# A change to a kernel

A Trainium2 kernel in raw Bass. Each change is traced through the code before it is run; then its result is given, and at the end why.

## The inputs

From the reference program:

~~~python
kernel_name = 'mk_cond_seq_d2_seqx_r2_06de17'
~~~

The reference program's inputs, by name, type and shape:

~~~text
x: float32 [8, 512, 512]
cond_2048: float32 [8, 1024]
mask_BxSx1_fk1: float32 [8, 512, 1]
L0_cond_ln_w: float32 [512]
L0_cond_ln_b: float32 [512]
L0_cond_Wq: float32 [512, 512]
L0_cond_bq: float32 [512]
L0_cond_Wk: float32 [512, 512]
L0_cond_bk: float32 [512]
L0_cond_Wv: float32 [512, 512]
L0_cond_bv: float32 [512]
L0_cond_W_emb: float32 [1024, 1024]
L0_cond_b_emb: float32 [1024]
L0_cond_ln2_w: float32 [512]
L0_cond_ln2_b: float32 [512]
L0_cond_W_out: float32 [512, 512]
L0_cond_b_out: float32 [512]
L1_cond_ln_g: float32 [512]
L1_cond_ln_b: float32 [512]
L1_cond_ada_w: float32 [1536, 1024]
L1_cond_ada_b: float32 [1536]
L1_cond_in_proj_w: float32 [2048, 512]
L1_cond_conv_w: float32 [1024, 4]
L1_cond_conv_b: float32 [1024]
L1_cond_x_proj_w: float32 [96, 1024]
L1_cond_dt_proj_w: float32 [1024, 64]
L1_cond_dt_proj_b: float32 [1024]
L1_cond_A_log: float32 [1024, 16]
L1_cond_D_param: float32 [1024]
L1_cond_out_proj_w: float32 [512, 1024]
~~~

## The kernel

This version passes the check below. Parts that the changes do not touch are left out, as marked.

~~~python
from contextlib import ExitStack
import concourse.bass as bass
from concourse import mybir
F32 = mybir.dt.float32
ALU = mybir.AluOpType
ACT = mybir.ActivationFunctionType
AX = mybir.AxisListType
P = 128
EPS = 1e-5
MASK_BIAS = 1e6
def build(nc, d):
    B, T, D = d["x"].shape
    TT, DT = T // P, D // P
    H = 8
    DH = D // H
    PAIRS = H // 2
    KC = d["cond"].shape[1]
    DI = d["w_out2"].shape[0]
    CT = DI // P
    N = 16
    R = 64
    XP = R + 2 * N
    NU = 2
    UN = N // NU
    NG = 4
    GN = N // NG
    WR = 4
    UB = CT * UN
    assert (TT, DT, CT, XP) == (4, 4, 8, 96)
    col, at = {}, 0
# ... lines 31 to 33 left out
        col[name] = at
        at += n
    NCOL = at
    assert NCOL == d["cols"].shape[1]
    ctx = ExitStack()
    with ctx:
        def sb(name, n):
            return ctx.enter_context(nc.sbuf_tensor(name, [P, n], F32))
        def sem(name):
            return ctx.enter_context(nc.semaphore(name))
        cols = sb("cols", NCOL)
# ... lines 45 to 54 left out
        stats = sb("stats", TT * 6)
        mv = sb("mv", TT * 2)
# ... lines 57 to 64 left out
        mv3 = sb("mv3", TT * 2)
        rstd3 = sb("rstd3", TT)
        nmr3 = sb("nmr3", TT)
# ... lines 68 to 81 left out
        TD = TT * D
        ARENA = 37888
        arena = sb("arena", ARENA)
        def views(*sizes):
            out, o = [], 0
            for n in sizes:
                out.append(arena[:, o:o + n])
                o += n
            assert o <= ARENA, o
            return out
# ... lines 92 to 99 left out
        xn, xr, xh, ek, q_sb, v_sb, y_sb = (tiled(a, TT) for a in (a_xn, a_xr, a_xh, a_ek, a_q, a_v, a_y))
        xnT, ekT, eqT, sT, xhT = (tiled(a, DT) for a in (a_xnT, a_ekT, a_eqT, a_sT, a_xhT))
# ... lines 102 to 114 left out
        bankA = ctx.enter_context(nc.psum_tensor("bankA", [P, 4, 512], F32))
        bankB = ctx.enter_context(nc.psum_tensor("bankB", [P, 4, 512], F32))
# ... lines 117 to 119 left out
        S = {n: sem(n) for n in (
# ... lines 121 to 132 left out
        STEPS = [["D1", "Z1", "O0"], ["D2", "O1", "O2"], ["D3", "Z2", "O3", "I0"], ["D4", "I1", "I2", "Z3", "I3"],
                 ["D5", "I4", "I5", "Z4", "I6"], ["D6", "I7", "Z5"], ["D7", "Z6", "P"], ["D8", "Z7", "Z8"]]
        assert STEPS[-1][-1] == f"Z{CT}"
        PRODUCTS = {"D": 1, "Z": DT, "O": CT, "I": DT, "P": CT}
        def has(name, first, last):
            return not (first and name[0] == "O") and not (last and (name[0] in "IP" or name[1:] == str(CT)))
        def batch_jobs(first, last):
            return [n for step in STEPS for n in step if has(n, first, last)]
        def spread(c, first, last):
            seq = []
            for n in STEPS[c]:
                if has(n, first, last):
                    seq += [(n, k) for k in range(PRODUCTS[n[0]])]
            share = max(len(seq), 3 * UN // 2)
            return [[x for n, x in enumerate(seq) if n * UN // share == k] for k in range(UN)]
        def read_at(late, kinds, first, last):
            out = [[] for _ in range(UB)]
            for c in range(CT):
                for e, part in enumerate(spread(c, first, last)):
                    for name, k in part:
                        if k == PRODUCTS[name[0]] - 1 and name[0] in kinds and name != f"Z{CT}":
                            out[min(c * UN + e + late, UB - 1)].append(name)
            return out
        DVE_AHEAD, ACT_AHEAD, POOL_AHEAD = 3, 4, 3
        JOBS_A_BATCH = len(batch_jobs(False, False))
# ... lines 158 to 169 left out
        def job(copy, it, name):
            n = number[copy, name]
            k = n // 2
            return n % 2, (it * JOBS_A_BATCH + k if copy in ("odd", "even") else k)
        def job_before(copy, it):
            n = number[copy, "D1"] - 1
            k = n // 2
            return n % 2, (it * JOBS_A_BATCH + k if copy in ("odd", "even") else k)
        COPIES_LOOP = [("odd", 1), ("even", 2)]
        def l0_iterations(eng, body):
            body(0, False, True, True)
            body(1, True, True, True)
            with eng.Fori(2, B - 1) as i:
                body(i, True, True, True)
            body(B - 1, True, True, False)
            body(B, True, False, False)
        def l1_iterations(eng, body):
            body("first", 0, 0, 0, True, False)
            with eng.Fori(0, B // 2 - 1) as it:
                for copy, off in COPIES_LOOP:
                    body(copy, it, it * 2 + off, off % 2, False, False)
            body("last", 0, B - 1, (B - 1) % 2, False, True)
        def started(b):
            return not (isinstance(b, int) and b == 0)
        BY_LAST_USE = (1, 2, 3, 0)
        def second(b):
            return isinstance(b, int) and b == 1
        block = ctx.enter_context(nc.Block())
        @block.sync
        def _(sp_):
            sp_.dma_start(cols[:, :], d["cols"]).then_inc(S["cols_in"], 16)
            sp_.dma_start(xn, d["x"][0].rearrange("(t p) n -> p t n", p=P)).then_inc(S["x_in"], 16)
            for w, name, s in ((wk, "wk", "wk_in"), (wq, "wq", "wq_in"), (wv, "wv", "wv_in")):
                sp_.dma_start(w, d[name].rearrange("(k p) n -> p k n", p=P)).then_inc(S[s], 16)
# ... lines 204 to 210 left out
            def second_weights():
                sp_.wait_ge(S["gate_row"], 1)
                sp_.dma_start(d["gate_d"], gate_sb[0:B, :]).then_inc(S["gate_stored"], 16)
                sp_.dma_start(w_in, d["w_in"].rearrange("(k p) n -> p k n", p=P)).then_inc(S["w2_in"], 16)
                sp_.dma_start(w_out2, d["w_out2"].rearrange("(k p) n -> p k n", p=P)).then_inc(S["w2_in"], 16)
                sp_.dma_start(w_xp, d["w_xp"].rearrange("(k p) n -> p k n", p=P)).then_inc(S["w2_in"], 16)
                sp_.dma_start(w_dt, d["w_dt"]).then_inc(S["w2_in"], 16)
            def l0(i, prev, cur_, nxt):
                if cur_:
                    if started(i):
                        sp_.wait_ge(S["kb_done"], DT * i)
                        sp_.sem_inc(S["sync_passed"], 1)
                    sp_.dma_start(maskrow, d["mask"][bass.ds(i, 1), :].to_broadcast([P, T])).then_inc(S["mask_in"], 16)
                if prev:
                    if second(i):
                        sp_.wait_ge(S["emb_mm"], 1)
                    else:
                        sp_.wait_ge(S["x1_stored"], 16 * (i - 1))
                        sp_.sem_inc(S["sync_passed"], 1)
                        sp_.wait_ge(S["xh_done"], TT * (i - 1))
                        sp_.sem_inc(S["sync_passed"], 1)
                    sp_.dma_start(xr, d["x"][bass.ds(i - 1, 1), :, :].rearrange("a (t p) n -> p (a t) n", p=P)).then_inc(S["xr_in"], 16)
                if cur_ and not nxt:
                    sp_.wait_ge(S["v_mm"], TT * B)
                    sp_.wait_ge(S["xh_stored"], 16)
                    load_xm(0, 0)
                if nxt:
                    sp_.wait_ge(S["xnT_mm"], DT * (i + 1))
                    sp_.sem_inc(S["sync_passed"], 1)
                    sp_.dma_start(xn, d["x"][bass.ds(i + 1, 1), :, :].rearrange("a (t p) n -> p (a t) n", p=P)).then_inc(S["x_in"], 16)
                if prev:
                    sp_.wait_ge(S["x1_done"], TT * i)
                    sp_.sem_inc(S["sync_passed"], 1)
                    sp_.dma_start(d["x1"][bass.ds(i - 1, 1), :, :].rearrange("a (t p) n -> p (a t) n", p=P), xr).then_inc(S["x1_stored"], 16)
                    sp_.wait_ge(S["xhT_sb"], DT * i)
                    sp_.sem_inc(S["sync_passed"], 1)
                    sp_.dma_start(d["xh"][bass.ds(i - 1, 1), :, :].rearrange("a (m p) t -> p (a m) t", p=P), xhT).then_inc(S["xh_stored"], 16)
                if not started(i):
                    second_weights()
            def load_xm(b, par):
                sp_.dma_start(xmT[par], d["xh"][bass.ds(b, 1), :, :].rearrange("a (m p) t -> p (a m) t", p=P)).then_inc(S["xm_in"], 16)
            def load_bc(b):
                sp_.wait_ge(S["xd_done"], b + 1)
                sp_.sem_inc(S["sync_passed"], 1)
                sp_.dma_start(d["bc_d"], xd[R:XP, :]).then_inc(S["bcd_stored"], 16)
                sp_.wait_ge(S["bcd_stored"], 16 * (b + 1))
                sp_.sem_inc(S["sync_passed"], 1)
# ... lines 258 to 261 left out
                        sp_.sem_inc(S["sync_passed"], 1)
# ... lines 263 to 265 left out
                        sp_.sem_inc(S["sync_passed"], 1)
                    sp_.dma_start(a_cb[:, g * GN * T:(g + 1) * GN * T], rows[:, (N + g * GN) * T:(N + (g + 1) * GN) * T].to_broadcast([P, GN * T])).then_inc(c_in[g], 16)
            def outputs(b):
                rows = lambda name, t: d[name][bass.ds(b, 1), t * P:(t + 1) * P, :].rearrange("a p n -> p (a n)")
                if started(b):
                    sp_.wait_ge(S["o_scaled"], TT * b)
                    sp_.sem_inc(S["sync_passed"], 1)
                sp_.dma_start(gate_bc, d["gate_d"][bass.ds(b, 1), :].to_broadcast([P, D])).then_inc(S["gbc_in"], 16)
                for t in range(TT + 1):
                    if t < TT:
                        if t >= 2 or started(b):
                            sp_.wait_ge(out_stored[t % 2], 16 * (2 * b + t // 2))
                            sp_.sem_inc(S["sync_passed"], 1)
# ... lines 279 to 281 left out
                        sp_.sem_inc(S["sync_passed"], 1)
# ... lines 283 to 288 left out
            def l1(copy, it, b, par, first, last):
                if not last:
                    if not first:
                        sp_.wait_ge(S["reduced"], UB * b)
                        sp_.sem_inc(S["sync_passed"], 1)
                    load_xm(b + 1, 1 - par)
                if not first:
                    outputs(b - 1)
                if not last:
                    load_bc(b + 1)
# ... lines 299 to 303 left out
        def _(pe):
            def transposes(out, blocks):
                for k, blk in enumerate(blocks):
                    mm = pe.transpose(out[:, k * P:(k + 1) * P], blk, ident[:, :])
                return mm
            def product(out, lhs, rhs, kt):
                for k in range(kt):
                    mm = pe.matmul(out, lhs(k), rhs(k), start=(k == 0), stop=(k == kt - 1))
                return mm
            def conditions():
                pe.wait_ge(S["cond_act"], 1)
                pe.wait_ge(S["wemb_in"], 16)
                pe.wait_ge(S["xnT_sb"], DT)
                cv = cond[:, :].rearrange("p (k b) -> p k b", k=KC)
                for m in range(2 * DT):
                    mm = product(bankA[:, 1, m * B:(m + 1) * B], lambda k: w_emb[:, k, m * P:(m + 1) * P], lambda k: cv[:, k, :], KC)
                mm.then_inc(S["emb_mm"], 1)
                pe.wait_ge(S["wada_in"], 16)
                for m in range(2 * DT):
                    product(bankA[:, 2, m * B:(m + 1) * B], lambda k: w_ada[:, k, m * P:(m + 1) * P], lambda k: cv[:, k, :], KC)
                product(bankA[0:B, 3, :], lambda k: cv[:, k, :], lambda k: w_ada[:, k, 2 * D:3 * D], KC).then_inc(S["ada_mm"], 1)
            def next_norm(i):
                pe.wait_ge(S["xh_done"], TT * i)
                for m in BY_LAST_USE:
                    if m == 0 and not (isinstance(i, int) and i == B):
                        pe.wait_ge(S["att_sb"], 2 * (i + 1))
                    transposes(bankA[:, m, :], [xh[:, t, m * P:(m + 1) * P] for t in range(TT)]).then_inc(S["xhT_mm"], 1)
            def l0(i, prev, cur_, nxt):
                begun = started(i)
                if cur_:
                    pe.wait_ge(S["xn_done"], TT * (i + 1))
                    for m in range(DT):
                        if begun:
                            pe.wait_ge(S["ek_sb"], TT * i)
                            pe.wait_ge(S["att_sb"], 2 * i)
                            if not second(i):
                                pe.wait_ge(S["xhT_sb"], DT * (i - 1))
                        transposes(bankA[:, m, :], [xn[:, t, m * P:(m + 1) * P] for t in range(TT)]).then_inc(S["xnT_mm"], 1)
                    pe.wait_ge(S["xnT_sb"], DT * (i + 1))
                    if not begun:
                        pe.wait_ge(S["wk_in"], 16)
                    for m in range(DT):
                        if begun:
                            pe.wait_ge(S["y_sb"], TT * (i - 1) + m + 1)
                        product(bankB[:, m, :], lambda k: wk[:, k, m * P:(m + 1) * P], lambda k: xnT[:, k, :], DT).then_inc(S["kT_mm"], 1)
                if prev:
                    if not cur_:
                        pe.wait_ge(S["w2_in"], 64)
                        pe.wait_ge(S["y_sb"], TT * i)
                        whole("pre", 0, 0, ["I0", "I1", "I2"])
                        pe.wait_ge(S["xhT_sb"], DT * (i - 1))
                    pe.wait_ge(S["yn_done"], TT * i)
                    for m in range(DT):
                        transposes(bankA[:, m, :], [y_sb[:, t, m * P:(m + 1) * P] for t in range(TT)]).then_inc(S["yT_mm"], 1)
                    if not cur_:
                        whole("pre", 0, 0, ["I3"])
                if cur_:
                    if not begun:
                        pe.wait_ge(S["wq_in"], 16)
                    for t in range(TT):
                        pe.wait_ge(S["kb_done"], DT * i + t + 1)
                        product(bankB[:, t, :], lambda k: xnT[:, k, t * P:(t + 1) * P], lambda k: wq[:, k, :], DT).then_inc(S["q_mm"], 1)
                if prev:
                    pe.wait_ge(S["sT_done"], DT * i)
                    for t in range(TT):
                        product(bankA[:, t, :], lambda k: sT[:, k, t * P:(t + 1) * P], lambda k: wo[:, k, :], DT).then_inc(S["wo_mm"], 1)
                if not cur_:
                    whole("pre", 0, 0, ["I4", "I5", "I6", "I7"])
# ... lines 372 to 376 left out
                for t in range(TT):
                    pe.wait_ge(S["q_biased"], TT * i + t + 1)
                    product(bankB[:, t, :], lambda k: xnT[:, k, t * P:(t + 1) * P], lambda k: wv[:, k, :], DT).then_inc(S["v_mm"], 1)
                pe.wait_ge(S["k_exp"], DT * (i + 1))
                for t in range(TT):
                    if prev:
                        pe.wait_ge(S["x1_done"], TT * (i - 1) + t + 1)
                    transposes(bankA[:, t, :], [ekT[:, m, t * P:(t + 1) * P] for m in range(DT)]).then_inc(S["ekt_mm"], 1)
                pe.wait_ge(S["q_exp"], TT * (i + 1))
                for m in range(DT):
                    pe.wait_ge(S["v_done"], TT * i + m + 1)
                    transposes(bankB[:, m, :], [q_sb[:, t, m * P:(m + 1) * P] for t in range(TT)]).then_inc(S["eqT_mm"], 1)
                pe.wait_ge(S["ek_sb"], TT * (i + 1))
                for h in range(PAIRS):
                    mm = product(bankA[:, 0, h * P:(h + 1) * P], lambda t: ek[:, t, h * P:(h + 1) * P],
                                 lambda t: v_sb[:, t, h * P:(h + 1) * P], TT)
                mm.then_inc(S["att_mm"], 1)
                if prev:
                    next_norm(i)
                pe.wait_ge(S["att_sb"], 2 * (i + 1))
                pe.wait_ge(S["eqT_sb"], DT * (i + 1))
                for t in range(TT):
                    for h in range(PAIRS):
                        mm = pe.matmul(bankB[:, t, h * P:(h + 1) * P], eqT[:, h, t * P:(t + 1) * P], att[:, h, :], start=True, stop=True)
                    mm.then_inc(S["y_mm"], 1)
                if not begun:
                    conditions_after(pe)
            def conditions_after(pe):
                conditions()
                pe.wait_ge(S["emb_col"], 1)
                pe.wait_ge(S["ada_col"], 1)
                pe.wait_ge(S["gate_row"], 1)
            def run(copy, it, b, par, name, ks):
                bank, before = job(copy, it, name)
                out = gbank[bank]
                kind, j = name[0], int(name[1:] or 0)
                nb, npar = (0, 0) if copy == "pre" else (b + 1, 1 - par)
                if ks[0] == 0:
                    if number[copy, name] >= 2:
                        pe.wait_ge(freed[bank], before)
                    if kind == "I" and j == 0:
                        pe.wait_ge(S["xmT_done"], DT * (nb + 1))
                    elif kind == "P":
                        pe.wait_ge(S["u_done"], CT * (nb + 1))
                    elif kind == "D" and j in (0, CT):
                        pe.wait_ge(S["xd_done"], nb + 1)
                    elif kind == "O" and j == 0:
                        pe.wait_ge(S["y_done"], CT * (b + 1 if copy == "post" else b))
                for k in ks:
                    ends = dict(start=(k == 0), stop=(k == PRODUCTS[kind] - 1))
                    if kind == "I":
                        mm = pe.matmul(out, w_in[:, k, j * P:(j + 1) * P], xmT[npar][:, k, :], **ends)
                    elif kind == "P":
                        mm = pe.matmul(out[0:XP, :], w_xp[:, k, :], uy[npar][:, k, :], **ends)
                    elif kind == "D":
                        c = j % CT
                        mm = pe.matmul(out, w_dt[:, c * P:(c + 1) * P], xd[0:R, :], **ends)
                    elif kind == "Z":
                        c = j % CT
                        zp = npar if copy == "pre" or j == CT else par
                        mm = pe.matmul(out, w_in[:, k, DI + c * P:DI + (c + 1) * P], xmT[zp][:, k, :], **ends)
                    else:
                        opar = par if copy == "post" else 1 - par
                        mm = pe.matmul(out, uy[opar][:, k, j * P:(j + 1) * P], w_out2[:, k, :], **ends)
                if ks[-1] == PRODUCTS[kind] - 1:
                    mm.then_inc(filled[bank], 1)
            def whole(copy, b, par, names):
                for name in names:
                    run(copy, 0, b, par, name, range(PRODUCTS[name[0]]))
# ... lines 446 to 454 left out
                            mm = pe.matmul(ybank, ident[:, :], work[:, (c * UN + k) % WR, n, :],
                                           start=(k == 0 and n == 0), stop=(k == UN - 1 and n == NU - 1))
                        mm.then_inc(S["reduced"], 1)
                        for name in dict.fromkeys(n for n, _ in parts[k]):
                            run(copy, it, b, par, name, [q for n, q in parts[k] if n == name])
            pe.wait_ge(S["ident_made"], 2)
            l0_iterations(pe, l0)
            whole("pre", 0, 0, ["P", "D0", "Z0"])
            l1_iterations(pe, l1)
            whole("post", B - 1, (B - 1) % 2, [f"O{t}" for t in range(TT)])
        @block.scalar
        def _(act):
            act.wait_ge(S["cols_in"], 16)
            act.activation(neg_a[:, :], cols[:, col["a_log"]:col["a_log"] + N * CT], ACT.Exp).then_inc(S["nega"], 1)
            def normalise0(i):
                act.wait_ge(S["ln_norm"], 4 * (i + 1))
                for t in range(TT):
                    act.activation(xn[:, t, :], xn[:, t, :], ACT.Identity, scale=rstd[:, t:t + 1], bias=nmr[:, t:t + 1]).then_inc(S["xn_done"], 1)
            def xh_out(i):
                for n, m in enumerate(BY_LAST_USE):
                    act.wait_ge(S["xhT_mm"], DT * (i - 1) + n + 1)
                    if n == 0 and not second(i):
                        act.wait_ge(S["xh_stored"], 16 * (i - 1))
                    act.activation(xhT[:, m, :], bankA[:, m, :], ACT.Identity).then_inc(S["xhT_sb"], 1)
            def l0(i, prev, cur_, nxt):
                if cur_:
                    for m in range(DT):
                        if started(i) and m == 0:
                            act.wait_ge(S["v_mm"], TT * i)
                        act.wait_ge(S["xnT_mm"], DT * i + m + 1)
                        act.activation(xnT[:, m, :], bankA[:, m, :], ACT.Identity, scale=cols[:, col["ln_w"] + m:col["ln_w"] + m + 1],
                                       bias=cols[:, col["ln_b"] + m:col["ln_b"] + m + 1]).then_inc(S["xnT_sb"], 1)
                    if not started(i):
                        act.wait_ge(S["cond_in"], 16)
                        act.activation(cond[:, :], cond[:, :], ACT.Silu).then_inc(S["cond_act"], 1)
                    for m in range(DT):
                        act.wait_ge(S["kmax_done"], DT * i + m + 1)
                        act.activation(ekT[:, m, :], ekT[:, m, :], ACT.Exp, bias=nkmax[:, m:m + 1], accum_out=ksum[:, m:m + 1]).then_inc(S["k_exp"], 1)
                if prev and not cur_:
                    conv_starts(range(3))
                if prev:
                    act.wait_ge(S["cur0_set"], 2 * i)
                    for m in range(DT):
                        act.wait_ge(S["yT_mm"], DT * (i - 1) + m + 1)
                        if m == 0 and not second(i):
                            act.wait_ge(S["wo_mm"], TT * (i - 1))
                        act.activation(sT[:, m, :], bankA[:, m, :], ACT.Silu, scale=cur[:, m:m + 1], bias=cur[:, DT + m:DT + m + 1]).then_inc(S["sT_done"], 1)
                if prev and not cur_:
                    for j in range(3):
                        conv_silu(0, 0, j)
                    conv_starts(range(3, CT))
                if cur_:
                    for t in range(TT):
                        act.wait_ge(S["q_shift"], TT * i + t + 1)
                        act.activation(q_sb[:, t, :], q_sb[:, t, :], ACT.Exp).then_inc(S["q_exp"], 1)
                if prev:
                    act.wait_ge(S["ln3_norm"], 4 * i)
                    for t in range(TT):
                        if not second(i):
                            act.wait_ge(S["xhT_mm"], DT * (i - 1))
                        act.activation(xh[:, t, :], xr[:, t, :], ACT.Identity, scale=rstd3[:, t:t + 1], bias=nmr3[:, t:t + 1]).then_inc(S["xh_done"], 1)
                if cur_:
                    for m in range(DT):
                        act.wait_ge(S["eqT_mm"], DT * i + m + 1)
                        act.activation(eqT[:, m, :], bankB[:, m, :], ACT.Identity).then_inc(S["eqT_sb"], 1)
                    if prev:
                        xh_out(i)
                    if nxt:
                        normalise0(i + 1)
                    else:
                        condition(0, 0)
                    act.wait_ge(S["ln2_norm"], 4 * (i + 1))
                    for t in range(TT):
                        act.activation(y_sb[:, t, :], y_sb[:, t, :], ACT.Identity, scale=rstd2[:, t:t + 1], bias=nmr2[:, t:t + 1]).then_inc(S["yn_done"], 1)
                else:
                    xh_out(i)
            def condition(b, par):
                act.wait_ge(S["cur1_set"], 2 * (b + 1))
                act.wait_ge(S["xm_in"], 16 * (b + 1))
                for m in range(DT):
                    act.activation(xmT[par][:, m, :], xmT[par][:, m, :], ACT.Identity, scale=cur[:, 3 * DT + m:3 * DT + m + 1],
                                   bias=cur[:, 4 * DT + m:4 * DT + m + 1]).then_inc(S["xmT_done"], 1)
            def conv_start(copy, it, name, b, npar):
                j = int(name[1])
                bank, before = job(copy, it, name)
                act.wait_ge(filled[bank], before + 1)
                act.activation(uy[npar][:, j, :], gbank[bank], ACT.Identity, scale=cols[:, col["conv_w"] + 4 * j + 3:col["conv_w"] + 4 * j + 4],
                               bias=cols[:, col["conv_b"] + j:col["conv_b"] + j + 1]).then_inc(S["conv_a"], 1)
            def conv_silu(b, npar, j):
                act.wait_ge(S["conv_tap"], 3 * (CT * b + j + 1))
                act.activation(uy[npar][:, j, :], uy[npar][:, j, :], ACT.Silu).then_inc(S["u_done"], 1)
            def evacuate_P(copy, it, b):
                bank, before = job(copy, it, "P")
                act.wait_ge(filled[bank], before + 1)
                if started(b):
                    act.wait_ge(S["bcd_stored"], 16 * b)
                act.activation(xd[0:XP, :], gbank[bank][0:XP, :], ACT.Identity).then_inc(S["xd_done"], 1)
                act.wait_ge(S["xd_done"], b + 1)
                act.sem_inc(freed[bank], 1)
            def softplus(copy, it, name, tile):
# ... lines 555 to 561 left out
                act.activation(dt[:, c % 2, :], gbank[bank], ACT.Relu, bias=bias)
                act.activation(sp, gbank[bank], ACT.Abs, bias=bias).then_inc(S["sp_step"], 1)
                act.wait_ge(S["sp_step"], 3 * tile + 1)
                act.sem_inc(freed[bank], 1)
                act.activation(sp, sp, ACT.Exp, scale=-1.0).then_inc(S["sp_step"], 1)
                act.wait_ge(S["sp_step"], 3 * tile + 2)
                act.activation(sp, sp, ACT.Ln, bias=1.0).then_inc(S["sp_step"], 1)
            def silu_z(bank, before, c, tile):
                act.wait_ge(filled[bank], before + 1)
                if not (isinstance(tile, int) and tile < 2):
                    act.wait_ge(S["y_done"], tile - 1)
                act.activation(sz[:, c % 2, :], gbank[bank], ACT.Silu).then_inc(S["sz_done"], 1)
                act.wait_ge(S["sz_done"], tile + 1)
                act.sem_inc(freed[bank], 1)
            def conv_starts(tiles):
                for j in tiles:
                    conv_start("pre", 0, f"I{j}", 0, 0)
            normalise0(0)
            l0_iterations(act, l0)
            for j in range(3, CT):
                conv_silu(0, 0, j)
            evacuate_P("pre", 0, 0)
            act.wait_ge(S["dA_zeroed"], 1)
            softplus("pre", 0, "D0", 0)
            def l1(copy, it, b, par, first, last):
# ... lines 587 to 621 left out
        def _(dve):
            def column(name, j):
                return cols[:, col[name] + j:col[name] + j + 1]
            def moments(src, st, m_v, s, before):
                for t in range(TT):
                    e = dve.bn_stats(st[:, 6 * t:6 * t + 6], src[:, t, :])
                e.then_inc(s, 1)
                dve.wait_ge(s, before + 1)
                dve.memset(spare[:, :], 0.0)
                for t in range(TT):
                    e = dve.bn_aggr(m_v[:, 2 * t:2 * t + 2], st[:, 6 * t:6 * t + 6])
                e.then_inc(s, 1)
# ... lines 634 to 638 left out
            def columns():
                v = embv[:, :].rearrange("p (m b) -> p m b", m=2 * DT)
                a = adav[:, :].rearrange("p (m b) -> p m b", m=2 * DT)
                def vec(name, n=DT):
                    return cols[:, col[name]:col[name] + n].rearrange("p (m a) -> p m a", a=1).to_broadcast([P, n, B])
                dve.wait_ge(S["emb_mm"], 1)
                dve.tensor_tensor(v, bankA[:, 1, 0:2 * DT * B].rearrange("p (m b) -> p m b", b=B), vec("b_emb", 2 * DT), ALU.add).then_inc(S["emb_col"], 1)
                dve.wait_ge(S["ada_mm"], 1)
                dve.tensor_tensor(a, bankA[:, 2, 0:2 * DT * B].rearrange("p (m b) -> p m b", b=B), vec("b_ada", 2 * DT), ALU.add).then_inc(S["ada_col"], 1)
                dve.wait_ge(S["gate_b_in"], 16)
                dve.tensor_tensor(gate_sb[0:B, :], bankA[0:B, 3, :], gate_b[0:B, :], ALU.add).then_inc(S["gate_row"], 1)
                dve.wait_ge(S["emb_col"], 1)
                dve.wait_ge(S["ada_col"], 1)
                by_batch = lambda x: x[:, :].rearrange("p (b m) -> p m b", b=B)
                for n, (out_scale, out_shift, scale, shift, w, b) in enumerate((
                        (scale0, shift0, v[:, 0:DT, :], v[:, DT:, :], "ln2_w", "ln2_b"),
                        (scale1, shift1, a[:, DT:, :], a[:, 0:DT, :], "g1", "b1"))):
                    dve.tensor_scalar(scale, scale, 1.0, None, ALU.add).then_inc(S["pre_step"], 1)
                    dve.wait_ge(S["pre_step"], 4 * n + 2)
                    dve.tensor_tensor(by_batch(out_scale), scale, vec(w), ALU.mult).then_inc(S["pre_step"], 1)
                    dve.tensor_tensor(by_batch(out_shift), scale, vec(b), ALU.mult).then_inc(S["pre_step"], 1)
                    dve.wait_ge(S["pre_step"], 4 * n + 4)
                    dve.tensor_tensor(by_batch(out_shift), by_batch(out_shift), shift, ALU.add).then_inc(S["pre_step"], 1)
                dve.wait_ge(S["pre_step"], 9)
            def heads(x):
                return x.rearrange("p (h e) -> p h e", h=H)
            def spread(x, n):
                return x.rearrange("p (h a) -> p h a", a=1).to_broadcast([P, H, n])
            def l0(i, prev, cur_, nxt):
                begun = started(i)
                if prev:
                    if not second(i):
                        dve.wait_ge(S["sT_done"], DT * (i - 1))
                    dve.tensor_copy(cur[:, 0:DT], scale0[:, bass.ds((i - 1) * DT, DT)]).then_inc(S["cur0_set"], 1)
                    dve.tensor_copy(cur[:, DT:2 * DT], shift0[:, bass.ds((i - 1) * DT, DT)]).then_inc(S["cur0_set"], 1)
                if cur_:
                    if begun:
                        dve.wait_ge(S["mbv_done"], i)
                    else:
                        dve.wait_ge(S["cols_in"], 16)
                    dve.tensor_copy(cur[:, 2 * DT:3 * DT], cols[:, bass.ds(i * TT + col["mask"], TT)]).then_inc(S["curm_set"], 1)
                    dve.wait_ge(S["mask_in"], 16 * (i + 1))
                    dve.tensor_scalar(maskrow, maskrow, 1.0, MASK_BIAS, ALU.subtract, ALU.mult).then_inc(S["maskb_done"], 1)
# ... lines 682 to 693 left out
                            dve.wait_ge(S["bc_in"], 48)
                            if begun:
                                dve.wait_ge(S["eqT_mm"], DT * i)
                        dve.tensor_tensor(q_sb[:, t, :], bankB[:, t, :], bq_bc, ALU.add).then_inc(S["q_biased"], 1)
                        dve.wait_ge(S["q_biased"], TT * i + t + 1)
                        dve.tensor_reduce(nqmax[:, t, :], heads(q_sb[:, t, :]), AX.X, ALU.max, negate=True).then_inc(S["q_max"], 1)
                if prev and not cur_:
                    for j in range(CT // 2):
                        taps("pre", 0, f"I{j}", 0, 0)
                if prev:
                    dve.wait_ge(S["xr_biased"], i)
                    for t in range(TT):
                        dve.wait_ge(S["wo_mm"], TT * (i - 1) + t + 1)
                        dve.tensor_tensor(xr[:, t, :], bankA[:, t, :], xr[:, t, :], ALU.add).then_inc(S["x1_done"], 1)
                    dve.wait_ge(S["x1_done"], TT * i)
                    moments(xr, stats3, mv3, S["ln3_step"], 2 * (i - 1))
# ... lines 710 to 714 left out
                for t in range(TT):
                    dve.wait_ge(S["v_mm"], TT * i + t + 1)
                    if t == 0:
                        dve.wait_ge(S["mbv_done"], i + 1)
# ... lines 719 to 722 left out
                for t in range(TT):
                    dve.wait_ge(S["ekt_mm"], TT * i + t + 1)
                    dve.tensor_copy(ek[:, t, :], bankA[:, t, :]).then_inc(S["ek_sb"], 1)
                for t in range(TT):
                    dve.wait_ge(S["q_exp"], TT * i + t + 1)
                    dve.tensor_reduce(qsum[:, t, :], heads(q_sb[:, t, :]), AX.X, ALU.add).then_inc(S["q_sum"], 1)
                dve.wait_ge(S["q_sum"], TT * (i + 1))
                dve.reciprocal(a_sm[:, 80:112], a_sm[:, 48:80]).then_inc(S["q_rec"], 1)
                if nxt:
                    dve.wait_ge(S["x_in"], 16 * (i + 2))
                    moments(xn, stats, mv, S["ln_step"], 2 * (i + 1))
                dve.wait_ge(S["att_mm"], i + 1)
                dve.wait_ge(S["k_rec"], i + 1)
                pa = bankA[:, 0, :].rearrange("p (h e) -> p h e", h=PAIRS)
                for s in range(2):
                    rows = slice(s * DH, (s + 1) * DH)
                    rk = rksum[rows, :].rearrange("p (h a) -> p h a", a=1).to_broadcast([DH, PAIRS, DH])
                    dve.tensor_tensor(att[rows, :, s * DH:(s + 1) * DH], pa[rows, :, s * DH:(s + 1) * DH], rk, ALU.mult).then_inc(S["att_sb"], 1)
                dve.wait_ge(S["q_rec"], i + 1)
                for t in range(TT):
# ... lines 743 to 749 left out
            def condition_columns(b):
                if started(b):
                    dve.wait_ge(S["xmT_done"], DT * b)
                dve.tensor_copy(cur[:, 3 * DT:4 * DT], scale1[:, bass.ds(b * DT, DT)]).then_inc(S["cur1_set"], 1)
                dve.tensor_copy(cur[:, 4 * DT:5 * DT], shift1[:, bass.ds(b * DT, DT)]).then_inc(S["cur1_set"], 1)
            def taps(copy, it, name, b, npar):
                j = int(name[1])
                bank, before = job(copy, it, name)
                dve.wait_ge(S["conv_a"], CT * b + j + 1)
                u = uy[npar][:, j, :]
                for s in range(1, 4):
                    dve.scalar_tensor_tensor(u[:, s:T], gbank[bank][:, 0:T - s], column("conv_w", 4 * j + 3 - s), u[:, s:T],
                                             ALU.mult, ALU.add).then_inc(S["conv_tap"], 1)
                    dve.wait_ge(S["conv_tap"], 3 * (CT * b + j) + s)
                dve.sem_inc(freed[bank], 1)
            def make_dtu(b, par, c):
                tile = CT * b + c
                dve.wait_ge(S["dt_done"], tile + 1)
                if c == 0:
                    dve.wait_ge(S["u_done"], CT * (b + 1))
                if c or started(b):
                    dve.wait_ge(S["bx_done"], tile * UN)
                dve.tensor_tensor(dtu, dt[:, c % 2, :], uy[par][:, c, :], ALU.mult).then_inc(S["dtu_done"], 1)
                dve.wait_ge(S["dtu_done"], tile + 1)
            def times_b(b, c, k, started_):
                u = UB * b + c * UN + k
                if started_:
                    dve.wait_ge(S["reduced"], u - WR + 1)
                if c == 0 and k % 2 == 0:
                    dve.wait_ge(b_in[k // 2], 16 * (b + 1))
                two = dtu.rearrange("p (a t) -> p a t", a=1).to_broadcast([P, NU, T])
                dve.tensor_tensor(work[:, (c * UN + k) % WR, :, :], two, b_bc[:, NU * k:NU * (k + 1), :], ALU.mult).then_inc(S["bx_done"], 1)
            def gate_y(b, par, c):
                dve.wait_ge(S["reduced"], UB * b + (c + 1) * UN)
                dve.scalar_tensor_tensor(uy[par][:, c, :], uy[par][:, c, :], column("d_par", c), ybank, ALU.mult, ALU.add).then_inc(S["y_raw"], 1)
            def output(copy, it, name, b):
                t = int(name[1])
                bank, before = job(copy, it, name)
                dve.wait_ge(filled[bank], before + 1)
                if t == 0:
                    dve.wait_ge(S["gbc_in"], 16 * (b + 1))
                n = TT * b + t
                if t or started(b):
                    dve.wait_ge(S["res_added"], n)
                dve.tensor_tensor(o_tmp, gbank[bank], gate_bc, ALU.mult).then_inc(S["o_scaled"], 1)
                dve.wait_ge(S["o_scaled"], n + 1)
                dve.sem_inc(freed[bank], 1)
# ... lines 797 to 835 left out
        def _(pool):
# ... lines 837 to 843 left out
            pool.wait_ge(S["half_made"], 3)
            def norm_factors(m_v, rs, nm, made, s, n):
                pairs = m_v[:, :].rearrange("p (t two) -> p t two", two=2)
                pool.wait_ge(made, 2 * (n + 1))
                pool.tensor_tensor(var_eps[:, :], pairs[:, :, 1], eps_col[:, :], ALU.add).then_inc(s, 1)
                pool.wait_ge(s, 4 * n + 1)
                pool.tensor_tensor(rs[:, :], var_eps[:, :], minus_half[:, :], ALU.pow).then_inc(s, 1)
                pool.wait_ge(s, 4 * n + 2)
                pool.tensor_tensor(nm[:, :], pairs[:, :, 0], rs[:, :], ALU.mult).then_inc(s, 1)
                pool.wait_ge(s, 4 * n + 3)
                pool.tensor_tensor(nm[:, :], zero_col[:, :], nm[:, :], ALU.subtract).then_inc(s, 1)
            norm_factors(mv, rstd, nmr, S["ln_step"], S["ln_norm"], 0)
            pool.wait_ge(S["bc_in"], 48)
            def l0(i, prev, cur_, nxt):
                if cur_:
                    pool.wait_ge(S["curm_set"], i + 1)
                    if started(i):
                        pool.wait_ge(S["att_mm"], i)
                    for t in range(TT):
                        e = pool.tensor_tensor(v_sb[:, t, :], bv_bc, cur[:, 2 * DT + t:2 * DT + t + 1].to_broadcast([P, D]), ALU.mult)
                    e.then_inc(S["mbv_done"], 1)
                if prev:
                    pool.wait_ge(S["xr_in"], 16 * i)
                    pool.tensor_tensor(xr, xr, bo_bc.rearrange("p (a n) -> p a n", a=1).to_broadcast([P, TT, D]), ALU.add).then_inc(S["xr_biased"], 1)
                if cur_:
                    for t in range(TT):
                        pool.wait_ge(S["q_max"], TT * i + t + 1)
                        q = q_sb[:, t, :].rearrange("p (h e) -> p h e", h=H)
                        m = nqmax[:, t, :].rearrange("p (h a) -> p h a", a=1).to_broadcast([P, H, DH])
                        pool.tensor_tensor(q, q, m, ALU.add).then_inc(S["q_shift"], 1)
                if prev:
                    norm_factors(mv3, rstd3, nmr3, S["ln3_step"], S["ln3_norm"], i - 1)
                if nxt:
                    norm_factors(mv, rstd, nmr, S["ln_step"], S["ln_norm"], i + 1)
                if cur_:
                    norm_factors(mv2, rstd2, nmr2, S["ln2_step"], S["ln2_norm"], i)
            l0_iterations(pool, l0)
            def add_dt(tile, c):
                pool.wait_ge(S["sp_step"], 3 * (tile + 1))
                pool.tensor_tensor(dt[:, c % 2, :], dt[:, c % 2, :], sp, ALU.add).then_inc(S["dt_done"], 1)
            def gate(b, par, c):
                tile = CT * b + c
                pool.wait_ge(S["y_raw"], tile + 1)
                pool.wait_ge(S["sz_done"], tile + 1)
                pool.tensor_tensor(uy[par][:, c, :], uy[par][:, c, :], sz[:, c % 2, :], ALU.mult).then_inc(S["y_done"], 1)
            def residual(b, t):
                pool.wait_ge(S["o_scaled"], TT * b + t + 1)
                pool.wait_ge(res_in[t % 2], 16 * (2 * b + t // 2 + 1))
                pool.tensor_tensor(res[:, t % 2, :], res[:, t % 2, :], o_tmp, ALU.add).then_inc(S["res_added"], 1)
# ... lines 893 to 917 left out
IN = ("x", "mask", "cond", "cols", "wk", "wq", "wv", "wo", "bq", "bv", "b_out", "w_emb", "w_ada", "gate_b",
      "w_in", "w_out2", "w_xp", "w_dt")
def kernel(**inputs):
# ... lines 921 to 924 left out
    L0, L1 = "L0_cond_", "L1_cond_"
    def col(v):
        return v.reshape(-1, 128).T
    def col2(w):
        return w.reshape(-1, 128, w.shape[1]).transpose(1, 0, 2).reshape(128, -1)
    B, T, D = a["x"].shape
    cols = np.concatenate([
        col(a[L0 + "ln_w"]), col(a[L0 + "ln_b"]), col(a[L0 + "bk"]), col(a[L0 + "b_emb"]), col(a[L0 + "ln2_w"]),
        col(a[L0 + "ln2_b"]), col(a[L1 + "ln_g"]), col(a[L1 + "ln_b"]), col(a[L1 + "ada_b"]), col2(a[L1 + "conv_w"]),
        col(a[L1 + "conv_b"]), col(a[L1 + "dt_proj_b"]), col2(a[L1 + "A_log"]), col(a[L1 + "D_param"]),
        col(a["mask_BxSx1_fk1"].reshape(-1))], axis=1)
# ... lines 936 to 945 left out
    for name in IN:
        arrays[name] = np.ascontiguousarray(arrays[name])
        d[name] = nc.dram_tensor("in_" + name, arrays[name].shape, F32, kind="ExternalInput").ap()
    d["out"] = nc.dram_tensor("out", (B, T, D), F32, kind="ExternalOutput").ap()
    d["x1"] = nc.dram_tensor("x1_d", (B, T, D), F32, kind="Internal").ap()
    d["xh"] = nc.dram_tensor("xh_d", (B, D, T), F32, kind="Internal").ap()
    d["bc_d"] = nc.dram_tensor("bc_d", (32, T), F32, kind="Internal").ap()
    d["gate_d"] = nc.dram_tensor("gate_d", (B, D), F32, kind="Internal").ap()
# ... lines 954 to 957 left out
~~~

## The check

Each version is built for the chip and then run in the instruction-level simulator with its race detector on. The run must end, and the outputs must be finite and agree with the reference within bounds. A version can fail by a data race, a semaphore race, a deadlock, NaN or inf, wrong values, a read of memory that it has not written, or a refusal by the build. The simulator fills memory that was never written with NaN and refuses most reads of bytes that still belong to an earlier tile.

## Change 1, to the kernel above

~~~diff
--- before.py
+++ after.py
@@ -216,6 +216,10 @@
                 sp_.dma_start(w_xp, d["w_xp"].rearrange("(k p) n -> p k n", p=P)).then_inc(S["w2_in"], 16)
                 sp_.dma_start(w_dt, d["w_dt"]).then_inc(S["w2_in"], 16)
             def l0(i, prev, cur_, nxt):
+                if nxt:
+                    sp_.wait_ge(S["xnT_mm"], DT * (i + 1))
+                    sp_.sem_inc(S["sync_passed"], 1)
+                    sp_.dma_start(xn, d["x"][bass.ds(i + 1, 1), :, :].rearrange("a (t p) n -> p (a t) n", p=P)).then_inc(S["x_in"], 16)
                 if cur_:
                     if started(i):
                         sp_.wait_ge(S["kb_done"], DT * i)
@@ -234,10 +238,6 @@
                     sp_.wait_ge(S["v_mm"], TT * B)
                     sp_.wait_ge(S["xh_stored"], 16)
                     load_xm(0, 0)
-                if nxt:
-                    sp_.wait_ge(S["xnT_mm"], DT * (i + 1))
-                    sp_.sem_inc(S["sync_passed"], 1)
-                    sp_.dma_start(xn, d["x"][bass.ds(i + 1, 1), :, :].rearrange("a (t p) n -> p (a t) n", p=P)).then_inc(S["x_in"], 16)
                 if prev:
                     sp_.wait_ge(S["x1_done"], TT * i)
                     sp_.sem_inc(S["sync_passed"], 1)
@@ -328,17 +328,14 @@
                     if m == 0 and not (isinstance(i, int) and i == B):
                         pe.wait_ge(S["att_sb"], 2 * (i + 1))
                     transposes(bankA[:, m, :], [xh[:, t, m * P:(m + 1) * P] for t in range(TT)]).then_inc(S["xhT_mm"], 1)
+            def transpose_x(i, n):
+                m = BY_LAST_USE[n]
+                if n == 0:
+                    pe.wait_ge(S["xn_done"], TT * (i + 1))
+                transposes(bankA[:, m, :], [xn[:, t, m * P:(m + 1) * P] for t in range(TT)]).then_inc(S["xnT_mm"], 1)
             def l0(i, prev, cur_, nxt):
                 begun = started(i)
                 if cur_:
-                    pe.wait_ge(S["xn_done"], TT * (i + 1))
-                    for m in range(DT):
-                        if begun:
-                            pe.wait_ge(S["ek_sb"], TT * i)
-                            pe.wait_ge(S["att_sb"], 2 * i)
-                            if not second(i):
-                                pe.wait_ge(S["xhT_sb"], DT * (i - 1))
-                        transposes(bankA[:, m, :], [xn[:, t, m * P:(m + 1) * P] for t in range(TT)]).then_inc(S["xnT_mm"], 1)
                     pe.wait_ge(S["xnT_sb"], DT * (i + 1))
                     if not begun:
                         pe.wait_ge(S["wk_in"], 16)
@@ -399,6 +396,10 @@
                     for h in range(PAIRS):
                         mm = pe.matmul(bankB[:, t, h * P:(h + 1) * P], eqT[:, h, t * P:(t + 1) * P], att[:, h, :], start=True, stop=True)
                     mm.then_inc(S["y_mm"], 1)
+                    if nxt:
+                        if prev:
+                            pe.wait_ge(S["xhT_sb"], DT * (i - 1) + t + 1)
+                        transpose_x(i + 1, t)
                 if not begun:
                     conditions_after(pe)
             def conditions_after(pe):
@@ -458,6 +459,8 @@
                         for name in dict.fromkeys(n for n, _ in parts[k]):
                             run(copy, it, b, par, name, [q for n, q in parts[k] if n == name])
             pe.wait_ge(S["ident_made"], 2)
+            for n in range(DT):
+                transpose_x(0, n)
             l0_iterations(pe, l0)
             whole("pre", 0, 0, ["P", "D0", "Z0"])
             l1_iterations(pe, l1)
@@ -470,6 +473,13 @@
                 act.wait_ge(S["ln_norm"], 4 * (i + 1))
                 for t in range(TT):
                     act.activation(xn[:, t, :], xn[:, t, :], ACT.Identity, scale=rstd[:, t:t + 1], bias=nmr[:, t:t + 1]).then_inc(S["xn_done"], 1)
+            def x_out(i):
+                if started(i):
+                    act.wait_ge(S["v_mm"], TT * i)
+                for n, m in enumerate(BY_LAST_USE):
+                    act.wait_ge(S["xnT_mm"], DT * i + n + 1)
+                    act.activation(xnT[:, m, :], bankA[:, m, :], ACT.Identity, scale=cols[:, col["ln_w"] + m:col["ln_w"] + m + 1],
+                                   bias=cols[:, col["ln_b"] + m:col["ln_b"] + m + 1]).then_inc(S["xnT_sb"], 1)
             def xh_out(i):
                 for n, m in enumerate(BY_LAST_USE):
                     act.wait_ge(S["xhT_mm"], DT * (i - 1) + n + 1)
@@ -478,12 +488,6 @@
                     act.activation(xhT[:, m, :], bankA[:, m, :], ACT.Identity).then_inc(S["xhT_sb"], 1)
             def l0(i, prev, cur_, nxt):
                 if cur_:
-                    for m in range(DT):
-                        if started(i) and m == 0:
-                            act.wait_ge(S["v_mm"], TT * i)
-                        act.wait_ge(S["xnT_mm"], DT * i + m + 1)
-                        act.activation(xnT[:, m, :], bankA[:, m, :], ACT.Identity, scale=cols[:, col["ln_w"] + m:col["ln_w"] + m + 1],
-                                       bias=cols[:, col["ln_b"] + m:col["ln_b"] + m + 1]).then_inc(S["xnT_sb"], 1)
                     if not started(i):
                         act.wait_ge(S["cond_in"], 16)
                         act.activation(cond[:, :], cond[:, :], ACT.Silu).then_inc(S["cond_act"], 1)
@@ -507,6 +511,8 @@
                     for t in range(TT):
                         act.wait_ge(S["q_shift"], TT * i + t + 1)
                         act.activation(q_sb[:, t, :], q_sb[:, t, :], ACT.Exp).then_inc(S["q_exp"], 1)
+                if nxt:
+                    normalise0(i + 1)
                 if prev:
                     act.wait_ge(S["ln3_norm"], 4 * i)
                     for t in range(TT):
@@ -520,7 +526,7 @@
                     if prev:
                         xh_out(i)
                     if nxt:
-                        normalise0(i + 1)
+                        x_out(i + 1)
                     else:
                         condition(0, 0)
                     act.wait_ge(S["ln2_norm"], 4 * (i + 1))
@@ -577,6 +583,7 @@
                 for j in tiles:
                     conv_start("pre", 0, f"I{j}", 0, 0)
             normalise0(0)
+            x_out(0)
             l0_iterations(act, l0)
             for j in range(3, CT):
                 conv_silu(0, 0, j)
@@ -697,6 +704,9 @@
                         dve.tensor_tensor(q_sb[:, t, :], bankB[:, t, :], bq_bc, ALU.add).then_inc(S["q_biased"], 1)
                         dve.wait_ge(S["q_biased"], TT * i + t + 1)
                         dve.tensor_reduce(nqmax[:, t, :], heads(q_sb[:, t, :]), AX.X, ALU.max, negate=True).then_inc(S["q_max"], 1)
+                if nxt:
+                    dve.wait_ge(S["x_in"], 16 * (i + 2))
+                    moments(xn, stats, mv, S["ln_step"], 2 * (i + 1))
                 if prev and not cur_:
                     for j in range(CT // 2):
                         taps("pre", 0, f"I{j}", 0, 0)
@@ -728,9 +738,6 @@
                     dve.tensor_reduce(qsum[:, t, :], heads(q_sb[:, t, :]), AX.X, ALU.add).then_inc(S["q_sum"], 1)
                 dve.wait_ge(S["q_sum"], TT * (i + 1))
                 dve.reciprocal(a_sm[:, 80:112], a_sm[:, 48:80]).then_inc(S["q_rec"], 1)
-                if nxt:
-                    dve.wait_ge(S["x_in"], 16 * (i + 2))
-                    moments(xn, stats, mv, S["ln_step"], 2 * (i + 1))
                 dve.wait_ge(S["att_mm"], i + 1)
                 dve.wait_ge(S["k_rec"], i + 1)
                 pa = bankA[:, 0, :].rearrange("p (h e) -> p h e", h=PAIRS)
@@ -871,10 +878,10 @@
                         q = q_sb[:, t, :].rearrange("p (h e) -> p h e", h=H)
                         m = nqmax[:, t, :].rearrange("p (h a) -> p h a", a=1).to_broadcast([P, H, DH])
                         pool.tensor_tensor(q, q, m, ALU.add).then_inc(S["q_shift"], 1)
-                if prev:
-                    norm_factors(mv3, rstd3, nmr3, S["ln3_step"], S["ln3_norm"], i - 1)
                 if nxt:
                     norm_factors(mv, rstd, nmr, S["ln_step"], S["ln_norm"], i + 1)
+                if prev:
+                    norm_factors(mv3, rstd3, nmr3, S["ln3_step"], S["ln3_norm"], i - 1)
                 if cur_:
                     norm_factors(mv2, rstd2, nmr2, S["ln2_step"], S["ln2_norm"], i)
             l0_iterations(pool, l0)
~~~

### Trace

1. The diff, hunk by hunk.
 - Sync `l0`: the load of `xn` for batch i+1 (waits `xnT_mm`, increments `x_in`) moves from after the `xr` load to the head of the body.
 - PE: new `transpose_x(i, n)` writes `bankA[:, BY_LAST_USE[n], :]` from `xn` and increments `xnT_mm`. The old transposes at the head of `l0` go, with their waits on `xn_done`, `ek_sb`, `att_sb` and `xhT_sb`.
 - PE `l0` tail: after each `y_mm` product, `transpose_x(i + 1, t)`, behind `xhT_sb` only if `prev`.
 - PE prologue: four `transpose_x(0, n)`.
 - ACT: new `x_out(i)` copies bankA to `xnT` in the order 1, 2, 3, 0 and increments `xnT_sb`. The old copies at the head of `l0` go.
 - ACT: `normalise0(i + 1)` moves up to before the `xh` activations; `x_out(i + 1)` takes its old place; `x_out(0)` joins the prologue.
 - DVE: `moments(xn, ...)` moves up to just after the q maxima.
 - Pool: the `mv` factors now come before the `mv3` factors.

2. Sync, first trips. Body 0 waits `xnT_mm` >= 4, which the PE prologue supplies from `xn_done` 4, then loads x[1] (`x_in` 32). Only afterwards does it issue `maskrow` and reach `second_weights`, which waits `gate_row`. Body 1 waits `xnT_mm` >= 8, from the tail of PE body 0. That needs `xn_done` 8, from `normalise0(1)`, from `ln_norm` 8, from `ln_step` 4, from `x_in` 32, already issued in body 0. Does a cycle arise through `gate_row`? PE `conditions` comes after the tail transposes of body 0, and those need nothing that sync issues after `second_weights`. No cycle. A middle trip i waits `xnT_mm` >= 4(i+1), from the tail of PE body i-1; the prior sync body's `xhT_sb` wait at 4(i-1) is met by `xh_out(i-1)`, which precedes the same ACT body's `x_out`. The chain runs forward.

3. Overwrite of `xn`: the DMA waits for all four transposes of batch i, each of which reads `xn` after `xn_done` 4(i+1). The earlier moments and normalise reads come before those. That is the same guard on the same bytes.

4. DVE, Pool and ACT order. `moments` for i+1 writes `stats` and `mv`. Is Pool's read of the old `mv` over? `x_in` 16(i+2) follows `xnT_mm` 4(i+1), which follows `xn_done`, which follows `ln_norm` 4(i+1), the last Pool step reading `mv`. The same chain frees `rstd` and `nmr`. `var_eps` is shared on Pool: the `mv3` add follows the wait `4 * n + 2` of the `mv` call, so its old pow read is finished. ACT now waits `ln_norm` before `ln3_norm`, the order in which Pool now makes them. DVE reaches `moments` after `q_max`, with no dependence on `q_exp` or `xh_done`. These orders agree.

5. `xnT` overwrite. `x_out(i)` waits `v_mm` >= 4i, which is the wv product, last of the three products reading `xnT` of batch i-1. PE then begins body i with `xnT_sb` >= 4(i+1), so all four slices are written before `kT_mm`. The permuted order does not matter for a wait on the full four.

6. bankA in the tail of a body with `prev`, for example i = 2. `transpose_x(3, 0)` writes bank 1 after `xhT_sb` >= 4*1+1 = 5, the first copy of `xh_out(2)`, which reads bank 1 in the same order. At t = 3 bank 0 waits 8. PE then enters body 3 and waits `xnT_sb` 16 before anything else; its next bankA writes, the `yT_mm` transposes, therefore come after the ACT reads. Closed by `pe.wait_ge(S["xnT_sb"], DT * (i + 1))`. Body B-1 has `nxt` False, so no tail transposes are issued; body B keeps its `xhT_sb` wait.

7. bankA in the tail of body 0, `prev` False. Before the tail, PE has waited `ek_sb` >= 4 (DVE has read banks 0 to 3 of the ekt transposes) and `att_sb` >= 2 (DVE has read bank 0). So the tail's writes to banks 1, 2, 3 and 0 are safe against earlier readers. What follows on PE? `if not begun: conditions_after(pe)`, which calls `conditions()` at once. That is a neighbour the old order did not have here: formerly batch 1's transposes came after `conditions_after`, behind its waits on `emb_col`, `ada_col` and `gate_row`.

8. `conditions()` with the new neighbour. It waits `cond_act` >= 1, `wemb_in` >= 16, and `pe.wait_ge(S["xnT_sb"], DT)`, that is >= 4. Then it writes `bankA[:, 1, m * B:(m + 1) * B]`, then bank 2 after `wada_in`, then `bankA[0:B, 3, :]`. At this point banks 1, 2, 3 hold the transposed x of batch 1. Who must still read them? ACT `x_out(1)`, with waits `v_mm` >= 4 and `xnT_mm` >= 5, 6, 7, 8; its reads raise `xnT_sb` from 4 to 8. Is the wait for 4 enough? `x_out(0)` already takes `xnT_sb` to 4 before body 0's first product, so it passes at once and says nothing about `x_out(1)`.

9. Does another wait order them? `cond_act` is incremented by ACT near the head of its body 0, long before `x_out(1)`. `wemb_in` and `wada_in` are DMA counts. The tail's own waits (`eqT_sb` 4, `att_sb` 2, `xn_done` 8) are all reached before ACT's `x_out(1)`: on ACT, `normalise0(1)` and the eqT copies precede it. So nothing holds the PE write to bank 1 until ACT has read it. `x_out(1)` for bank 1 can start only after `xnT_mm` 5, but bank 2 needs 6 and bank 3 needs 7, and the PE runs straight on from 8 into `conditions`.

10. Consequence. The ACT read of `bankA[:, 1, :]`, 2 and 3 and the PE products into those banks are unordered. The Trainium skill's PSUM page says software must guard PSUM by bank and quadrant: a TensorE write beside a ScalarE read of one bank collides, and the hardware does not arbitrate. If PE comes first, columns of batch 1's `xnT` become condition products, since the bytes overlap. If ACT comes first in time it is luck; a happens-before detector still flags the pair.

11. Remaining places. DVE `columns` reads banks 1 to 3 after `emb_mm` and `ada_mm`, and PE waits for its three increments before body 1, so that side holds. The lines left out of PE `l0` (372 to 376) lie before the q-biased loop and do not stand between the tail and `conditions`. New operands are the old ones with the same shapes, so the build has nothing new to refuse.

12. Weighing. No deadlock chain was found, and counts agree on each moved wait. The missing order between `x_out(1)` and `conditions()` on bankA 1, 2 and 3 exists on every schedule, because the only related wait has the old threshold `DT`. It occurs in body 0, before any output could show wrong values. The forecast is a data race on PSUM.

Verdict before the run: it fails with a data race (chance of passing: 4 in 100).

### Result

The version failed with a data race.

~~~text
PsumBankConflict: PSUM bank conflict (core 0): PE WRITE(bankA) and the earlier Activation READ(bankA) both use PSUM bank 1, partitions 0-31, and nothing orders them: the earlier instruction is Activation instruction #27 and engine PE is only synchronized with Activation instructions through #26.
Prior Instruction I-3331 : ACT Activation wait:S[xnT_mm]>=5 out=[dt.float32@arena_set+18944:[[37888, 128], [1, 512]]] in=[dt.float32@bankA_set+512:[[2048, 128], [1, 512]], dt.float32@cols_set+5:[[264, 128], [1, 1]], dt.float32@cols_set+1:[[264, 128], [1, 1]], 0] func=ActivationFunctionType.Identity  update:S[xnT_sb]++1
Current Instruction I-681 :  PE Matmult wait:S[xnT_sb]>=4 out=[dt.float32@bankA_set+512:[[2048, 128], [1, 8]]] in=[dt.float32@cond_sb_set:[[64, 128], [1, 8]], dt.float32@arena_set+8192:[[37888, 128], [1, 128]]] start_tensor_calc=True stop_tensor_calc=False tile_size=(128, 128) tile_position=(0, 0) 
~~~

## Trying a fix

Steps 8 to 10 found it: PE I-681, the first condition product, writes bank 1 behind only `xnT_sb` >= 4. ACT #27, I-3331, is `x_out(1)` reading that bank after `xnT_mm` >= 5. The wait must count all four new copies, hence 8, which also covers banks 2 and 3.

~~~diff
--- before.py
+++ after.py
@@ -314,5 +314,5 @@
                 pe.wait_ge(S["cond_act"], 1)
                 pe.wait_ge(S["wemb_in"], 16)
-                pe.wait_ge(S["xnT_sb"], DT)
+                pe.wait_ge(S["xnT_sb"], 2 * DT)
                 cv = cond[:, :].rearrange("p (k b) -> p k b", k=KC)
                 for m in range(2 * DT):
~~~

`xnT_sb` reaches 8 only after `x_out(1)` has read banks 1, 2, 3 and 0, so every condition product follows those reads. The new risk is a deadlock, but ACT reaches `x_out(1)` on `v_mm` 4 and `xnT_mm` 5 to 8, all raised before `conditions()`, and nothing printed before it needs `emb_mm` or `ada_mm`. The other moved waits traced through cleanly; left-out lines and arena overlaps remain the doubt. Chance of passing: 90 in 100.

The patched version passed the check.

The run confirms that the raised threshold orders the condition products after `x_out(1)`; the patched version was not run on a chip. It cures the fault and keeps the moved work. One claim is too strong: the wait "must count all four new copies, hence 8". `BY_LAST_USE = (1, 2, 3, 0)` puts bank 0 last and `conditions()` leaves it alone, so 7 would cover banks 1 to 3. The extra count makes the products wait for the bank 0 copy as well, an order that they do not need.

## Why change 1 failed

The rule comes from the Trainium skill's PSUM page: a TensorE write and a ScalarE read of one bank and quadrant must be ordered by a semaphore, because the hardware does not arbitrate.

In the passing kernel batch 1's transposes came after `conditions_after`, so the threshold `DT` counted every ACT copy from bankA to `xnT` issued so far.

A chip is exposed too: an overlap collides, and a PE write landing first spoils `xnT` of batch 1.

The trace in hindsight. Steps 7 to 9 decided it and hold. Step 4 slips in one detail: the last Pool step that reads `mv` is the product that takes `ln_norm` to 4i + 3, while the step that makes 4(i+1) reads `nm`; its conclusion stands. Recounted: `xnT_sb` is 7 once banks 1 to 3 are read and 8 after bank 0; `xhT_sb` is 5 for i = 2, t = 0; `ln_step` is 4 for `normalise0(1)`. The patched version differs from the failing one in that threshold alone, so its pass supports, for the simulator, the no-deadlock reading of step 2, the order of engines in step 4 and the bankA checks of step 6. No second fault showed.

To carry over. When work for the next iteration is moved ahead of a one-time block that reuses the same PSUM banks, recount each semaphore threshold in that block against the new readers of those banks.
